# A change to a kernel

A Trainium2 kernel in raw Bass. Each change is traced through the code before it is run; then its result is given, and at the end why.

## The kernel

This version passes the check below. Parts that the changes do not touch are left out, as marked.

~~~python
from contextlib import ExitStack
import concourse.bass as bass
from concourse import mybir
F32 = mybir.dt.float32
I32 = mybir.dt.int32
BF16 = mybir.dt.bfloat16
ALU = mybir.AluOpType
ACT = mybir.ActivationFunctionType
AX = mybir.AxisListType
P = 128
SHIFTS = (0, -32, -16, -4, -1, 1, 4, 16, 32)
HALO = 32
BIG = 1e30
EPS = 1e-5
def decoder(nc, x, ctx_in, w_qkv, w_out, w_r, w_k, w_v, mu_r, mu_k, gate_w, value_w, gamma, beta,
            in_pat, proc_w, proc_v, out_w, out_pat, out, wave_d, wave_r, upto=99):
    B, L, D = x.shape
    TOK = B * L
    NT = TOK // P
    NG = 4
    G = TOK // NG
    TB = L // P
    S = ctx_in.shape[1]
    SB_ = S - P
    HEADS, HD, SEG, DIL, BLK = 16, 16, 512, 8, 64
    KEYS = SEG // DIL
    NPAIR = HEADS // 2
    NSH = len(SHIFTS)
    W = 64
    C = L // W
    SKEW = 2
    T = S + SKEW * (C - 1)
    NIN, NPROC, NOUT, DPV = in_pat.shape[0], proc_w.shape[0], out_w.shape[0], proc_v.shape[1]
    KIN, KPROC, KOUT = max(NIN // 8, 64), max(NPROC // 8, 32), max(NOUT // 8, 64)
    with ExitStack() as top:
        block_stack = ExitStack()
        def sb(stack, name, shape, dt=F32):
            return stack.enter_context(nc.sbuf_tensor(name, shape, dt))
        def sem(name):
            return top.enter_context(nc.semaphore(name))
        X = sb(top, "X", [P, NT, D])
        XT = [sb(top, f"XT{i}", [P, 2, TOK]) for i in range(2)]
        ident = sb(top, "ident", [P, P])
        ones = sb(top, "ones", [P, P])
        nhalf = sb(top, "nhalf", [P, 4])
        nhalves = sb(top, "nhalves", [P, P])
        aah = sb(top, "aah", [P, 3])
        bigt = sb(top, "bigt", [P, C * B * T * W // P // 16])
        res = sb(top, "res", [P, 2, 4, D])
# ... lines 50 to 96 left out
        VW = L + 2 * HALO
        gs = sb(mix_mem, "gs", [P, 4, G])
        pr = sb(mix_mem, "pr", [P, 4, G])
        Vh = sb(mix_mem, "Vh", [P, 2, B, VW])
        acc = sb(mix_mem, "acc", [P, 2, 2, G])
        y2 = sb(mix_mem, "y2", [P, 4, D])
        mix_mem.close()
        a_mem.close()
        b_mem = ExitStack()
        Rc = sb(b_mem, "Rc", [P, 3, L + 1])
        Rp = sb(b_mem, "Rp", [P, 3, L + 1])
        iota2 = sb(b_mem, "iota2", [P, L])
        iotaf = sb(b_mem, "iotaf", [1, 2 * L])
        Zi = sb(b_mem, "Zi", [P, 3, 2 * L], I32)
        zrow = sb(b_mem, "zrow", [1, B, S + 1])
        zcol = sb(b_mem, "zcol", [P, 4, 2])
        w_mem = ExitStack()
        Drow = sb(w_mem, "Drow", [P, 3, L])
        Dw = sb(w_mem, "Dw", [64, T, W])
        RING = 64
        Rw = sb(w_mem, "Rw", [64, RING, W + 1])
        TC = T // 4
        Mw = sb(w_mem, "Mw", [64, 2, W])
        w_mem.close()
        p_mem = ExitStack()
        tmpa = sb(p_mem, "tmpa", [P, L])
        tmpb = sb(p_mem, "tmpb", [P, L])
        Zf = sb(p_mem, "Zf", [P, L])
        Pm = sb(p_mem, "Pm", [P, 4, L])
        owT = sb(p_mem, "owT", [P, NOUT])
        pv = sb(p_mem, "pv", [P, NPROC // P, DPV])
        op = sb(p_mem, "op", [P, NOUT // P, D])
        pwt_a = sb(p_mem, "pwt_a", [P, 3, NIN])
        p_mem.close()
        b_mem.close()
# ... lines 132 to 137 left out
        before = sb(c_mem, "before", [P, P])
        after = sb(c_mem, "after", [P, P])
        ones_h = sb(c_mem, "ones_h", [P, P], BF16)
        row = sb(c_mem, "row", [P, B, NIN])
        row2 = sb(c_mem, "row2", [P, NPROC])
        krow = sb(c_mem, "krow", [P, NIN])
        CR = 4
# ... lines 145 to 159 left out
        PW = len(pwt)
        c_mem.close()
        PS = top.enter_context(nc.psum_tensor("PS", [P, 8, 512], F32))
        TP = [PS[:, i, :] for i in range(2)]
        M = [PS[:, 2 + i, :] for i in range(6)]
        ld_wq, ld_ws, ld_wg, ld_ctx, ld_vec = (sem(n) for n in ("ld_wq", "ld_ws", "ld_wg", "ld_ctx", "ld_vec"))
        ld_x = [sem(f"ld_x{g}") for g in range(NG)]
        consts = sem("consts")
        tp_done, tp_out = sem("tp_done"), sem("tp_out")
        dv = sem("dv")
        q_mm, q_sb, k_mm, k_sb, v_mm, v_sb = (sem(n) for n in ("q_mm", "q_sb", "k_mm", "k_sb", "v_mm", "v_sb"))
        s_mm, s_sub, w_exp, nd_mm, o_sb = (sem(n) for n in ("s_mm", "s_sub", "w_exp", "nd_mm", "o_sb"))
        par_ok = sem("par_ok")
        NL = range(1, 7)
        pm = [None] + [sem(f"pm{n}") for n in NL]
        rs = [None] + [sem(f"rs{n}") for n in NL]
        vr = [None] + [sem(f"vr{n}") for n in NL]
        sd = [None] + [sem(f"sd{n}") for n in NL]
        xo = [None] + [sem(f"xo{n}") for n in NL]
        iv, isd = sem("iv"), sem("isd")
        l_mm, l_mx, l_exp = sem("l_mm"), sem("l_mx"), sem("l_exp")
        mix_sb, r_mm, r_sb, kk_mm, kk_rel, kk_sb = (sem(n) for n in ("mix_sb", "r_mm", "r_sb", "kk_mm", "kk_rel", "kk_sb"))
        vv_mm, vv_sb, halo, g_mm, g_sig, g_mul, acc_sb, at_mm, at_rd = (
            sem(n) for n in ("vv_mm", "vv_sb", "halo", "g_mm", "g_sig", "g_mul", "acc_sb", "at_mm", "at_rd"))
        wt_half, k_free, c_zero, big_ok = sem("wt_half"), sem("k_free"), sem("c_zero"), sem("big_ok")
        sq_sb, ah_sb, d_mm, d_sq, d_rt, dw_fill, big_st = (
            sem(n) for n in ("sq_sb", "ah_sb", "d_mm", "d_sq", "d_rt", "dw_fill", "big_st"))
        dw_st = [sem(f"dw_st{b}") for b in range(B)]
        dw_ld = [sem(f"dw_ld{c}") for c in range(4)]
        w_init, w_min, w_row, w_edge = (sem(n) for n in ("w_init", "w_min", "w_row", "w_edge"))
        rw_st = [sem(f"rw_st{i}") for i in range(-(-T // 16))]
        rrA_ld, rrB_ld, pad_ok, z_ok, io_f, z_mm, p_ok = (
            sem(n) for n in ("rrA_ld", "rrB_ld", "pad_ok", "z_ok", "io_f", "z_mm", "p_ok"))
        chased = [sem(f"chased{b}") for b in range(B)]
        ld_ip, ld_ow, ld_pv, ld_op = sem("ld_ip"), sem("ld_ow"), sem("ld_pv"), sem("ld_op")
        ld_pw = [sem(f"ld_pw{i}") for i in range(6)]
        pw_used = sem("pw_used")
        ow_t, ow_sb, a_mm, a_gelu, m_ok, bc_mm, bc_out, row2_free, kept_ok = (
            sem(n) for n in ("ow_t", "ow_sb", "a_mm", "a_gelu", "m_ok", "bc_mm", "bc_out", "row2_free", "kept_ok"))
        cmp_ok, rank_mm, p_pre, p_act, c_ok, e_arg, e_ok, wt_ok, tot_mm, agg_ok, oa_mm, oa_act, kc_mm, ko_ok, f_mm = (
# ... lines 200 to 204 left out
        TP_E = TP_X1 + NT
# ... lines 206 to 208 left out
        TP_IP = TP_X4 + NT
        TP_X5 = TP_IP + NIN // P
        SIDE = [range(0, 4), range(4, 9), range(9, 14), range(14, 19), range(19, 24), range(24, 28), range(28, 32), range(0)]
        NP_ = NPROC // P
        NQ = NIN // P
        assert NOUT == NIN
        def items(g):
            return [("new", 4 * g + j) for j in range(4)] + [("old", h) for h in range(g)]
        ITEMS = [(g, it) for g in range(4) for it in items(g)]
        OPS = [4 if kind == "old" else 2 if q % 4 == 3 else 3 for _, (kind, q) in ITEMS]
        ROWS = ([("in", 0, g) for g in range(4)] + [("in", 1, g) for g in range(3)] + [("proc", 0, g) for g in range(2)]
                + [("in", 1, 3)] + [("out", 0, g) for g in range(4)] + [("proc", 1, g) for g in range(2)]
                + [("out", 1, g) for g in range(4)])
        BEHIND = {u: [] for u in range(B * NQ)}
# ... lines 223 to 227 left out
                todo = [("rank", b, i) for i, (g_, _) in enumerate(ITEMS) if g_ == g]
                for k in range(4):
                    part = todo[2 * k:2 * k + 2]
                    BEHIND.setdefault(4 * n + 6 + k, [])
                    BEHIND[4 * n + 6 + k] += part
        PROC_AT = 29
        STEP = 16
        STORES = {}
        for t0 in range(0, T, STEP):
            n = min(T, t0 + STEP) - t0
            STORES[t0] = 2 * B if (t0 + 1) % RING + n > RING else B
        def stored(eng, t):
            eng.wait_ge(rw_st[t // STEP], 16 * STORES[t // STEP * STEP])
        block = block_stack.enter_context(nc.Block())
        def rows(w):
            return w.rearrange("(r p) c -> p r c", p=P)
        @block.sync
        def _(sp):
# ... lines 246 to 248 left out
            for g in range(NG):
                sp.dma_start(X[:, 4 * g:4 * g + 4, :], xt[:, 4 * g:4 * g + 4, :]).then_inc(ld_x[g], 16)
            sp.wait_ge(c_zero, 1)
            for b in range(B):
                sp.dma_start(ctxA[b][:, :], ctx_in[b, 0:P, :]).then_inc(ld_ctx, 16)
                sp.dma_start(ctxB[b][0:SB_, :], ctx_in[b, P:S, :]).then_inc(ld_ctx, 16)
                sp.dma_start(ctxBB[32 * b:32 * b + SB_, :], ctx_in[b, P:S, :]).then_inc(ld_ctx, 16)
            for n, w in enumerate((w_out, w_r, w_k, w_v, value_w)):
                sp.dma_start(raws[:, 2 * n:2 * n + 2, :], rows(w)).then_inc(ld_ws, 16)
# ... lines 258 to 272 left out
            def skewed(dram, b, i0, n):
                return bass.AP(tensor=dram.tensor, offset=dram.offset + b * C * T * W + i0 * W,
                               ap=[[W, n], [(T + SKEW) * W, C], [1, W]])
            def chunks(ap):
                return ap.rearrange("p (c w) -> p c w", w=W)
# ... lines 278 to 294 left out
            for t0 in list(range(0, T, STEP)):
                t1 = min(T, t0 + STEP)
                sp.wait_ge(w_row, t1)
                for b in range(B):
# ... lines 299 to 302 left out
                    if n0 < t1 - t0:
                        sp.dma_start(wave_r[b * C:(b + 1) * C, t0 + n0:t1, :],
                                     Rw[32 * b + 1:32 * b + 1 + C, 0:t1 - t0 - n0, 1:W + 1]).then_inc(rw_st[t0 // STEP], 16)
                if t0 < tA <= t1:
                    for s0 in range(0, t1, STEP):
                        sp.wait_ge(rw_st[s0 // STEP], 16 * STORES[s0])
                    sp.wait_ge(pad_ok, 6)
                    for b in range(B):
                        sp.dma_start(chunks(Rc[:, b, 1:L + 1]), skewed(wave_r, b, 0, P)).then_inc(rrA_ld, 16)
                        sp.dma_start(chunks(Rp[1:P, b, 1:L + 1]), skewed(wave_r, b, 0, P - 1)).then_inc(rrA_ld, 16)
            for s0 in range(0, T, STEP):
                sp.wait_ge(rw_st[s0 // STEP], 16 * STORES[s0])
            for b in range(B):
                q0 = 32 * b
                sp.dma_start(chunks(Rc[q0:q0 + SB_, 2, 1:L + 1]), skewed(wave_r, b, P, SB_)).then_inc(rrB_ld, 16)
                sp.dma_start(chunks(Rp[q0:q0 + SB_, 2, 1:L + 1]), skewed(wave_r, b, P - 1, SB_)).then_inc(rrB_ld, 16)
            if upto <= 5:
                sp.wait_ge(xo[5], NT)
                sp.dma_start(ot, X[:, :, :]).then_inc(out_st, 16)
                sp.wait_ge(out_st, 16)
                return
            sp.dma_start(pv[:, :, :], rows(proc_v)).then_inc(ld_pv, 16)
            sp.dma_start(op[:, :, :], rows(out_pat)).then_inc(ld_op, 16)
            for n in range(B * NP_):
                if n == 3:
                    sp.wait_ge(pm[5], NT)
                if n >= PW:
                    sp.wait_ge(pw_used, n - PW + 1)
                sp.dma_start(pwt[n % PW], rows(proc_w)[:, n % NP_, :]).then_inc(ld_pw[n % PW], 16)
            for g in range(NG):
                sp.wait_ge(xo[6], 4 * g + 4)
                sp.dma_start(ot[:, 4 * g:4 * g + 4, :], X[:, 4 * g:4 * g + 4, :]).then_inc(out_st, 16)
            sp.wait_ge(out_st, 16 * NG)
        def walk_back(eng, copy, b):
            z = 2 * (L - 1)
            for i in range(S - 1, -1, -1):
                if i == S - 1:
                    eng.wait_ge(z_ok, 1)
                if i == P - 1:
                    eng.wait_ge(z_ok, 2 + b)
                q = i if i < P else 32 * b + i - P
                z = eng.value_load(Zi[q:q + 1, b if i < P else 2, bass.ds(z, 1)], min_val=0, max_val=2 * L - 1)
                copy(zrow[:, b, i:i + 1], iotaf[:, bass.ds(z, 1)]).then_inc(chased[b], 1)
        @block.gpsimd
        def _(pool):
            nc.gpsimd.memset(ctxBB[:, :], 0.0).then_inc(c_zero, 1)
            nc.gpsimd.memset(ident[:, :], 0.0).then_inc(consts, 1)
            nc.gpsimd.memset(ones[:, :], 1.0).then_inc(consts, 1)
            nc.gpsimd.memset(nhalf[:, :], -0.5).then_inc(consts, 1)
            nc.gpsimd.iota(pidx[:, :], pattern=[[0, 1]], base=0, channel_multiplier=1).then_inc(consts, 1)
            nc.gpsimd.memset(vbd[:, :, :, :, :], 0.0).then_inc(consts, 1)
            nc.gpsimd.memset(halves[:, :, :], 0.0).then_inc(consts, 1)
            pool.wait_ge(consts, 6)
            nc.gpsimd.affine_select(out=ident[:, :], in_=ident[:, :], compare_op=ALU.not_equal, fill=1.0, base=0,
                                    pattern=[[-1, P]], channel_multiplier=1).then_inc(consts, 1)
            for h in range(2):
                pool.wait_ge(consts, 7 + h)
                nc.gpsimd.memset(halves[64 * h:64 * h + 64, h, :], 1.0).then_inc(consts, 1)
            pool.wait_ge(consts, 9)
            nc.gpsimd.memset(nhalves[:, :], -0.5).then_inc(consts, 1)
            nc.gpsimd.memset(bigt[:, :], BIG).then_inc(big_ok, 1)
            def inv_std(seen, made, g):
                pool.wait_ge(seen, g + 1)
                nc.gpsimd.tensor_tensor(rstd[:, 4 * g:4 * g + 4], ve[:, 4 * g:4 * g + 4], nhalf[:, :], ALU.pow).then_inc(made, 1)
            for n in range(1, min(3, upto) + 1):
# ... lines 368 to 374 left out
            if upto < 5:
                return
            pool.wait_ge(xo[4], NT)
            for c in range(4):
                nc.gpsimd.memset(Dw[:, TC * c:TC * (c + 1), :], BIG).then_inc(dw_fill, 1)
            nc.gpsimd.memset(Rc[:, :, 0:1], BIG).then_inc(pad_ok, 1)
            nc.gpsimd.memset(Rp[:, :, 0:1], BIG).then_inc(pad_ok, 1)
            nc.gpsimd.memset(Rp[0:1, 0, 1:L + 1], BIG).then_inc(pad_ok, 1)
            nc.gpsimd.memset(Rp[0:1, 1, 1:L + 1], BIG).then_inc(pad_ok, 1)
            nc.gpsimd.memset(Rc[:, 2, 1:L + 1], BIG).then_inc(pad_ok, 1)
            nc.gpsimd.memset(Rp[:, 2, 1:L + 1], BIG).then_inc(pad_ok, 1)
            nc.gpsimd.memset(zcol[:, :, :], BIG).then_inc(pad_ok, 1)
            nc.gpsimd.iota(Zi[:, 2, 0:L], pattern=[[2, L]], base=0, channel_multiplier=0).then_inc(io_f, 1)
            nc.gpsimd.iota(Zi[0:1, 0, :], pattern=[[1, 2 * L]], base=0, channel_multiplier=0).then_inc(io_f, 1)
            nc.gpsimd.memset(zrow[:, :, S:S + 1], float(2 * (L - 1))).then_inc(io_f, 1)
            pool.wait_ge(io_f, 3)
            nc.gpsimd.tensor_copy(iota2[:, :], Zi[:, 2, 0:L]).then_inc(io_f, 1)
            nc.gpsimd.tensor_copy(iotaf[:, :], Zi[0:1, 0, :]).then_inc(io_f, 1)
            pool.wait_ge(io_f, 5)
            walk_back(pool, nc.gpsimd.tensor_copy, 1)
            for g in range(NG):
                inv_std(vr[5], sd[5], g)
            if upto < 6:
                return
            pool.wait_ge(pm[5], NT)
            nc.gpsimd.memset(before[:, :], 1.0).then_inc(c_ok, 1)
            nc.gpsimd.memset(after[:, :], 1.0).then_inc(c_ok, 1)
            nc.gpsimd.memset(ones_h[:, :], 1.0).then_inc(c_ok, 1)
            pool.wait_ge(c_ok, 3)
            nc.gpsimd.affine_select(out=before[:, :], in_=before[:, :], compare_op=ALU.is_gt, fill=0.0, base=0,
                                    pattern=[[-1, P]], channel_multiplier=1).then_inc(c_ok, 1)
            nc.gpsimd.affine_select(out=after[:, :], in_=after[:, :], compare_op=ALU.is_gt, fill=0.0, base=0,
                                    pattern=[[1, P]], channel_multiplier=-1).then_inc(c_ok, 1)
            for g in range(NG):
                inv_std(vr[6], sd[6], g)
        @block.scalar
        def _(act):
            def pair(i):
                return TP[i % 2][:, 0:2 * P].rearrange("p (k c) -> p k c", k=2)
            def tp_copy(i, dst, n=P):
                act.wait_ge(tp_done, i + 1)
                nc.scalar.copy(dst, pair(i)[:, :, 0:n]).then_inc(tp_out, 1)
            def x_copy(first, buf, t):
                tp_copy(first + t, XT[buf][:, :, P * t:P * t + P])
# ... lines 419 to 484 left out
            for g in range(NG + 1):
                if g < NG:
                    for t in range(4 * g, 4 * g + 4):
                        x_copy(TP_X4, 0, t)
                    act.wait_ge(tp_out, TP_X4 + 4 * g + 4)
                    for k in range(2):
                        nc.scalar.activation(XT[1][:, k, G * g:G * g + G], XT[0][:, k, G * g:G * g + G], ACT.Square).then_inc(sq_sb, 1)
                if g >= 1:
                    b, h = (g - 1) // 2, (g - 1) % 2
                    for r in range(2):
# ... lines 495 to 497 left out
                        dst = Drow[q0:q0 + n, k, G * h:G * h + G]
                        act.wait_ge(d_mm, u + 1)
                        nc.scalar.activation(dst, M[u % 4][q0:q0 + n, :], ACT.Relu, scale=-1.0, bias=aah[q0:q0 + n, k:k + 1]).then_inc(d_sq, 1)
                        act.wait_ge(d_sq, u + 1)
                        nc.scalar.activation(dst, dst, ACT.Sqrt, scale=2.0).then_inc(d_rt, 1)
            for r in range(NIN // P):
                tp_copy(TP_IP + r, ipT[:, :, P * r:P * r + P])
            act.wait_ge(io_f, 5)
            walk_back(act, nc.scalar.copy, 0)
            if upto < 6:
                return
            for t in range(TB):
                x_copy(TP_X5, 1, t)
            def row_copy(what):
                s = ROWS.index(what)
                kind, b, g = what
                act.wait_ge(bc_mm, s + 1)
                if kind == "out":
                    act.wait_ge(kept_ok, b + 1)
                if kind == "proc" and b:
                    act.wait_ge(row2_free, b)
                dst = row2[:, 512 * g:512 * g + 512] if kind == "proc" else row[:, b, 512 * g:512 * g + 512]
                nc.scalar.copy(dst, TP[0]).then_inc(bc_out, 1)
            def proc_gelu(b):
                act.wait_ge(p_pre, b + 1)
                nc.scalar.activation(pact[:, :], pacc[:, :], ACT.Gelu).then_inc(p_act, 1)
            def behind(job):
                if job[0] == "turn":
                    x_copy(TP_X5, 1, job[1])
                elif job[0] == "row":
                    row_copy(job[1])
            def proc_exp(b):
                act.wait_ge(e_arg, b + 1)
                nc.scalar.activation(pex[:, :], pact[:, :], ACT.Exp, bias=sc[:, 1:2]).then_inc(e_ok, 1)
            def out_gelu(b):
                act.wait_ge(oa_mm, b + 1)
                nc.scalar.activation(oact[:, b, :], TP[1][:, 16:16 + NQ], ACT.Gelu).then_inc(oa_act, 1)
# ... lines 535 to 558 left out
        def _(pe):
            def turn(i, lo, hi, n=P):
                if i >= 2:
                    pe.wait_ge(tp_out, i - 1)
                nc.tensor.transpose(TP[i % 2][0:lo.shape[1], 0:n], lo, ident[0:n, 0:n])
                nc.tensor.transpose(TP[i % 2][0:hi.shape[1], P:P + n], hi, ident[0:n, 0:n]).then_inc(tp_done, 1)
            def turn_tile(i, src, n=P):
                turn(i, src[:, 0:P], src[:, P:2 * P], n)
            def accumulate(dst, parts, sem_=None):
                for i, (a, b_) in enumerate(parts):
                    last = nc.tensor.matmul(dst, a, b_, start=i == 0, stop=i == len(parts) - 1)
                if sem_ is not None:
                    last.then_inc(sem_, 1)
# ... lines 572 to 642 left out
            def turn_x(first, n):
                for t in range(NT):
                    pe.wait_ge(xo[n], t + 1)
                    turn_tile(first + t, X[:, t, :])
# ... lines 647 to 705 left out
            def turn_mixed(g):
                pe.wait_ge(acc_sb, 2 * g + 2)
                pe.wait_ge(at_rd, 4 * g) if g else None
                for j in range(4):
                    for c in range(2):
                        c0 = 256 * (j % 2) + P * c
                        last = nc.tensor.transpose(M[4 + j // 2][:, c0:c0 + P], acc[:, g % 2, c, P * j:P * j + P], ident[:, :])
                    last.then_inc(at_mm, 1)
# ... lines 714 to 728 left out
            for g in range(NG + 1):
# ... lines 730 to 733 left out
                if g >= 1:
                    b, h = (g - 1) // 2, g - 1
                    pe.wait_ge(sq_sb, 2 * g)
                    for r in range(2):
                        u = 2 * (g - 1) + r
                        pe.wait_ge(*((d_sq, u - 3) if u >= 4 else (g_sig, NG * 2 * NSH)))
                        q0, n = (0, P) if r == 0 else (32 * b, SB_)
                        cols = slice(0, P) if r == 0 else slice(P, S)
# ... lines 742 to 748 left out
            pe.wait_ge(d_sq, 2 * NG)
            for k in range(4):
                for j in range(4):
                    last = nc.tensor.transpose(M[2 + k][:, P * j:P * j + P], owraw[:, 4 * k + j, :], ident[:, :])
                last.then_inc(ow_t, 1)
            for b in range(B):
                pe.wait_ge(chased[b], S)
                pe.wait_ge(io_f, 3)
                for n, (i0, cnt_) in enumerate(((0, P), (P, SB_))):
                    q0 = 0 if n == 0 else 32 * b
                    for e in range(2):
                        last = nc.tensor.matmul(M[b][q0:q0 + cnt_, 2 * n + e:2 * n + e + 1], zrow[:, b, i0 + e:i0 + e + cnt_],
                                                ones[0:1, 0:1], start=True, stop=True)
                last.then_inc(z_mm, 1)
            for t in range(NT):
                b, c0 = t // TB, P * (t % TB)
                pe.wait_ge(p_ok, 2 * b + 2)
                if t >= 4:
                    pe.wait_ge(rs[5], t - 3)
                else:
                    pe.wait_ge(ow_sb, 4)
                accumulate(M[2 + t % 4][:, 0:D], [(Pm[:, b, c0:c0 + P], ctxA[b][:, :]), (Pm[:, 2 + b, c0:c0 + P], ctxBB[:, :])], pm[5])
            if upto < 6:
                return
            def turn_x5(t):
                pe.wait_ge(xo[5], t + 1)
                turn_tile(TP_X5 + t, X[:, t, :])
# ... lines 776 to 819 left out
            def behind(job):
                if job[0] == "turn":
                    turn_x5(job[1])
                elif job[0] == "row":
                    make_row(job[1])
                else:
                    rank(job[1], job[2])
            def chosen(b):
                pe.wait_ge(wt_ok, b + 1)
                nc.tensor.matmul(TP[1][:, 0:NP_], ones[:, :], wt[:, :], start=True, stop=True)
                for r in range(NP_):
                    last = nc.tensor.matmul(TP[1][:, 8:9], pv[:, r, :], wt[:, r:r + 1], start=r == 0, stop=r == NP_ - 1)
                last.then_inc(tot_mm, 1)
            def out_product(b):
                pe.wait_ge(agg_ok, b + 1)
                for q in range(NQ):
                    last = nc.tensor.matmul(TP[1][:, 16 + q:17 + q], owT[:, P * q:P * q + P], agg[:, :], start=True, stop=True)
                last.then_inc(oa_mm, 1)
            def rank_group(c, g):
                for i, (g_, _) in enumerate(ITEMS):
                    if g_ == g:
                        rank(c, i)
            def kept_columns(b):
                pe.wait_ge(kept_ok, 2 + b + 1)
                pe.wait_ge(oa_act, 2)
                for q in range(NQ):
                    last = nc.tensor.transpose(TP[1][:, 32 + q:33 + q], krow[0:1, P * q:P * q + P], ident[0:1, 0:1])
                last.then_inc(kc_mm, 1)
            def output(b):
                pe.wait_ge(ko_ok, b + 1)
                for q in range(NQ):
                    a = kept[:, q:q + 1]
                    last = nc.tensor.matmul(M[b][:, 0:D], bass.AP(tensor=a.tensor, offset=a.offset, ap=[a.ap[0], [0, P]]),
                                            op[:, q, :], start=q == 0, stop=q == NQ - 1)
                last.then_inc(f_mm, 1)
# ... lines 855 to 897 left out
        def _(dve):
            steps = [0]
            def tick(ins):
                ins.then_inc(dv, 1)
                steps[0] += 1
            def settle(but=0):
                dve.wait_ge(dv, steps[0] - but)
            V = nc.vector
            def moments(src, seen, g):
                for j in range(4):
                    tick(V.bn_stats(stat[:, j, :], src(j)))
                settle()
                for j in range(4):
                    tick(V.bn_aggr(mv[:, 4 * g + j, :], stat[:, j, :]))
                settle()
                V.tensor_scalar(ve[:, 4 * g:4 * g + 4], mv[:, 4 * g:4 * g + 4, 1], EPS, None, ALU.add).then_inc(seen, 1)
            def norm(n, g, summed):
                if g >= 2:
                    dve.wait_ge(xo[n], 4 * g - 4)
                elif g == 0 and n >= 2:
                    dve.wait_ge(xo[n - 1], NT)
                for j in range(4):
                    summed(4 * g + j, res[:, g % 2, j, :]).then_inc(rs[n], 1)
                dve.wait_ge(rs[n], 4 * g + 4)
                moments(lambda j: res[:, g % 2, j, :], vr[n], g)
            def apply(n, g):
                dve.wait_ge(sd[n], g + 1)
                for j in range(4):
                    t = 4 * g + j
                    V.tensor_scalar(X[:, t, :], res[:, g % 2, j, :], mv[:, t, 0:1], rstd[:, t:t + 1],
                                    ALU.subtract, ALU.mult).then_inc(xo[n], 1)
            def plus_x(n):
                def summed(t, dst):
                    dve.wait_ge(pm[n], t + 1)
                    return V.tensor_tensor(dst, M[t % 4][:, 0:D], X[:, t, :], ALU.add)
                return summed
# ... lines 934 to 990 left out
                    def summed(s, dst):
                        dve.wait_ge(pm[2], s + 1)
                        tick(V.reciprocal(rsum[:, s:s + 1], ssum[:, s:s + 1]))
                        settle()
                        return V.scalar_tensor_tensor(out=dst, in0=M[s % 4][:, 0:D], scalar=rsum[:, s:s + 1], in1=X[:, s, :], op0=ALU.mult, op1=ALU.add)
# ... lines 996 to 1024 left out
            def gated(t, dst):
                dve.wait_ge(pm[3], t + 1)
                tick(V.tensor_tensor(dst, M[t % 4][:, 0:D], rgate[:, t, :], ALU.mult))
                settle()
                return V.tensor_tensor(dst, dst, X[:, t, :], ALU.add)
# ... lines 1030 to 1043 left out
            def halos(b):
                dve.wait_ge(vv_sb, 4 * b + 4)
                for c in range(2):
                    V.tensor_copy(Vh[:, c, b, 0:HALO], Vh[:, c, b, L:L + HALO]).then_inc(halo, 1)
                    V.tensor_copy(Vh[:, c, b, HALO + L:], Vh[:, c, b, HALO:2 * HALO]).then_inc(halo, 1)
                dve.wait_ge(halo, 4 * b + 4)
            def mixed_norm(g):
                dve.wait_ge(at_mm, 4 * g + 4)
                def at(j):
                    return M[4 + j // 2][:, 256 * (j % 2):256 * (j % 2) + 256]
# ... lines 1054 to 1094 left out
            for t in range(T):
# ... lines 1096 to 1098 left out
                if t >= 1:
                    dve.wait_ge(w_row, t)
                V.tensor_tensor(Mw[:, t % 2, :], Rw[:, prev, 0:W], Rw[:, prev, 1:W + 1], ALU.min).then_inc(w_min, 1)
                if t >= 1:
                    if t + 1 >= RING:
# ... lines 1104 to 1106 left out
                if t >= 2:
                    dve.wait_ge(w_edge, t - 1)
                if t >= RING:
                    stored(dve, t - RING)
                V.tensor_tensor_scan(Rw[:, cur, 1:W + 1], Mw[:, t % 2, :], Dw[:, t, :], Rw[:, cur, 0:1] if t else 0.0,
                                     ALU.min, ALU.add).then_inc(w_row, 1)
            dve.wait_ge(pad_ok, 7)
            dve.wait_ge(io_f, 5)
            dve.wait_ge(w_row, T)
            for n, k in enumerate((2, 0, 1)):
                dve.wait_ge(*((rrB_ld, 64) if k == 2 else (rrA_ld, 64)))
                tick(V.tensor_tensor(tmpa[:, :], Rp[:, k, 0:L], Rp[:, k, 1:L + 1], ALU.min))
                tick(V.tensor_tensor(tmpb[:, :], Rp[:, k, 0:L], Rp[:, k, 1:L + 1], ALU.is_le))
                settle()
                tick(V.tensor_tensor(tmpa[:, :], Rc[:, k, 0:L], tmpa[:, :], ALU.is_ge))
                tick(V.tensor_tensor(tmpb[:, :], iota2[:, :], tmpb[:, :], ALU.subtract))
                settle()
                tick(V.tensor_tensor(tmpa[:, :], tmpa[:, :], tmpb[:, :], ALU.mult))
                settle()
                if n:
                    dve.wait_ge(z_ok, n)
                tick(V.tensor_tensor_scan(Zf[:, :], tmpa[:, :], tmpa[:, :], 0.0, ALU.max, ALU.max))
                settle()
                zf = Zf[:, :]
                V.tensor_copy(Zi[:, k, :].rearrange("p (c e) -> p c e", e=2),
                              bass.AP(tensor=zf.tensor, offset=zf.offset, ap=[zf.ap[0], zf.ap[1], [0, 2]])).then_inc(z_ok, 1)
            def warped(t, dst):
                dve.wait_ge(pm[5], t + 1)
                return V.tensor_tensor(dst, M[2 + t % 4][:, 0:D], X[:, t, :], ALU.add)
            for k in range(4):
                dve.wait_ge(ow_t, k + 1)
                V.tensor_copy(owT[:, 512 * k:512 * k + 512], M[2 + k]).then_inc(ow_sb, 1)
            for b in range(B):
                dve.wait_ge(z_mm, b + 1)
                tick(V.tensor_copy(zcol[:, b, :], M[b][:, 0:2]))
                tick(V.tensor_copy(zcol[32 * b:32 * b + SB_, 2 + b, :], M[b][32 * b:32 * b + SB_, 2:4]))
                settle()
                for k in (b, 2 + b):
                    if b or k > 1:
                        dve.wait_ge(p_ok, 2 * b + (1 if k > 1 else 0))
                    tick(V.tensor_scalar(tmpa[:, :], iota2[:, :], zcol[:, k, 0:1], None, ALU.is_ge))
                    settle()
                    V.scalar_tensor_tensor(out=Pm[:, k, :], in0=iota2[:, :], scalar=zcol[:, k, 1:2], in1=tmpa[:, :],
                                           op0=ALU.is_le, op1=ALU.mult).then_inc(p_ok, 1)
            for g in range(NG):
                norm(5, g, warped)
# ... lines 1153 to 1176 left out
            def row_ready(what):
                dve.wait_ge(bc_out, ROWS.index(what) + 1)
            def inputs(b, g):
                mean(b, g)
                row_ready(("in", b, g))
                compare(mact[:, b, :], row[:, b, :], g)
            def mean(b, g):
                dve.wait_ge(a_gelu, 2 * (NQ * b + 4 * g + 4))
                m = mact[:, b, 4 * g:4 * g + 4]
                tick(V.tensor_tensor(m, acts[:, b, 4 * g:4 * g + 4, 0], acts[:, b, 4 * g:4 * g + 4, 1], ALU.add))
                settle()
                V.tensor_scalar(m, m, 1.0 / L, None, ALU.mult).then_inc(m_ok, 1)
                dve.wait_ge(m_ok, 4 * b + g + 1)
            def keep(c, b, n, K):
                dve.wait_ge(rank_mm, len(ITEMS) * (c + 1))
                V.scalar_tensor_tensor(out=krow[0:n, :], in0=PS[0:n, 4:8, :].rearrange("p a b -> p (a b)"), scalar=float(K),
                                       in1=row[0:n, b, :], op0=ALU.is_lt, op1=ALU.mult).then_inc(kept_ok, 1)
                dve.wait_ge(kept_ok, c + 1)
# ... lines 1195 to 1230 left out
            def weights(b):
                dve.wait_ge(e_ok, b + 1)
                V.tensor_tensor(wt[:, :], pex[:, :], msk[:, :], ALU.mult).then_inc(wt_ok, 1)
            def aggregate(b):
                dve.wait_ge(tot_mm, b + 1)
                tick(V.tensor_reduce(sc[:, 2:3], TP[1][:, 0:NP_], AX.X, ALU.add))
                settle()
                tick(V.reciprocal(sc[:, 2:3], sc[:, 2:3]))
                settle()
                V.tensor_scalar(agg[:, :], TP[1][:, 8:9], sc[:, 2:3], None, ALU.mult).then_inc(agg_ok, 1)
            def out_group(b, g):
                row_ready(("out", b, g))
                compare(oact[:, b, :], row[:, b, :], g)
            def out_kept(b):
                keep(2 + b, b, 1, KOUT)
                dve.wait_ge(kc_mm, b + 1)
                V.tensor_copy(kept[:, :], TP[1][:, 32:32 + NQ]).then_inc(ko_ok, 1)
            def last_norm(b, g):
                if g == 0:
                    dve.wait_ge(f_mm, b + 1)
                norm(6, 2 * b + g, lambda t, dst: V.tensor_tensor(dst, M[b][:, 0:D], X[:, t, :], ALU.add))
# ... lines 1252 to 1291 left out
_INS = ["x", "ctx_1024", "L0_attn_Wqkv", "L0_attn_Wout", "L0_ffn_W_r", "L0_ffn_W_k", "L0_ffn_W_v", "L0_ffn_mu_r",
        "L0_ffn_mu_k", "L1_attn_gate_W", "L1_attn_value_W", "L1_attn_gamma", "L1_attn_beta", "L1_ffn_input_patterns",
        "L1_ffn_process_input_weights", "L1_ffn_process_values", "L1_ffn_output_input_weights", "L1_ffn_output_patterns"]
def build(nc, arrays_of, upto=99):
    args = [nc.dram_tensor(f"in_{n}", a.shape, F32, kind="ExternalInput").ap() for n, a in arrays_of.items()]
    out = nc.dram_tensor("out_0", arrays_of["x"].shape, F32, kind="ExternalOutput").ap()
    T = arrays_of["ctx_1024"].shape[1] + 2 * (arrays_of["x"].shape[1] // 64 - 1)
    C = arrays_of["x"].shape[1] // 64
    wave = [nc.dram_tensor(n, (2 * C, T, 64), F32, kind="Internal").ap() for n in ("wave_d", "wave_r")]
    decoder(nc, *args, out, *wave, upto=upto)
def kernel(**inputs):
    import numpy as np
    from concourse import bacc
    from concourse.bass_utils import run_bass_kernel_spmd
    nc = bacc.Bacc("TRN2", target_bir_lowering=False, num_devices=1)
    arrays = {n: np.ascontiguousarray(inputs[n]) for n in _INS}
    build(nc, arrays)
    r = run_bass_kernel_spmd(nc, [{f"in_{n}": a for n, a in arrays.items()}], core_ids=[0])
    return r.results[0]["out_0"]
~~~

## The check

Each version is built for the chip and then run in the instruction-level simulator with its race detector on. The run must end, and the outputs must be finite and agree with the reference within bounds. A version can fail by a data race, a semaphore race, a deadlock, NaN or inf, wrong values, a read of memory that it has not written, or a refusal by the build. The simulator fills memory that was never written with NaN and refuses most reads of bytes that still belong to an earlier tile.

## Change 1, to the kernel above

~~~diff
--- before.py
+++ after.py
@@ -40,7 +40,8 @@
             return top.enter_context(nc.semaphore(name))
         X = sb(top, "X", [P, NT, D])
         XT = [sb(top, f"XT{i}", [P, 2, TOK]) for i in range(2)]
-        ident = sb(top, "ident", [P, P])
+        identx = sb(top, "identx", [P, P + 1])
+        ident = identx[:, 0:P]
         ones = sb(top, "ones", [P, P])
         nhalf = sb(top, "nhalf", [P, 4])
         nhalves = sb(top, "nhalves", [P, P])
@@ -103,13 +104,17 @@
         mix_mem.close()
         a_mem.close()
         b_mem = ExitStack()
-        Rc = sb(b_mem, "Rc", [P, 3, L + 1])
-        Rp = sb(b_mem, "Rp", [P, 3, L + 1])
+        RR = sb(b_mem, "RR", [P, 2, 3, L + 1])
+        Rc = RR[:, 0, :, :]
+        Rp = RR[:, 1, :, :]
+        Zs = sb(b_mem, "Zs", [P, 3, L + 1])
         iota2 = sb(b_mem, "iota2", [P, L])
         iotaf = sb(b_mem, "iotaf", [1, 2 * L])
-        Zi = sb(b_mem, "Zi", [P, 3, 2 * L], I32)
+        Zi = sb(b_mem, "Zi", [P, 3, L], I32)
         zrow = sb(b_mem, "zrow", [1, B, S + 1])
         zcol = sb(b_mem, "zcol", [P, 4, 2])
+        en = sb(b_mem, "en", [P, 3])
+        yz = sb(b_mem, "yz", [P, 3])
         w_mem = ExitStack()
         Drow = sb(w_mem, "Drow", [P, 3, L])
         Dw = sb(w_mem, "Dw", [64, T, W])
@@ -121,8 +126,8 @@
         p_mem = ExitStack()
         tmpa = sb(p_mem, "tmpa", [P, L])
         tmpb = sb(p_mem, "tmpb", [P, L])
-        Zf = sb(p_mem, "Zf", [P, L])
-        Pm = sb(p_mem, "Pm", [P, 4, L])
+        Zf = sb(p_mem, "Zf", [P, 3, L])
+        Pm = RR[:, :, :, :].rearrange("p a k l -> p (a k l)")[:, 0:4 * L].rearrange("p (k l) -> p k l", k=4)
         owT = sb(p_mem, "owT", [P, NOUT])
         pv = sb(p_mem, "pv", [P, NPROC // P, DPV])
         op = sb(p_mem, "op", [P, NOUT // P, D])
@@ -169,7 +174,6 @@
         dv = sem("dv")
         q_mm, q_sb, k_mm, k_sb, v_mm, v_sb = (sem(n) for n in ("q_mm", "q_sb", "k_mm", "k_sb", "v_mm", "v_sb"))
         s_mm, s_sub, w_exp, nd_mm, o_sb = (sem(n) for n in ("s_mm", "s_sub", "w_exp", "nd_mm", "o_sb"))
-        par_ok = sem("par_ok")
         NL = range(1, 7)
         pm = [None] + [sem(f"pm{n}") for n in NL]
         rs = [None] + [sem(f"rs{n}") for n in NL]
@@ -181,15 +185,17 @@
         mix_sb, r_mm, r_sb, kk_mm, kk_rel, kk_sb = (sem(n) for n in ("mix_sb", "r_mm", "r_sb", "kk_mm", "kk_rel", "kk_sb"))
         vv_mm, vv_sb, halo, g_mm, g_sig, g_mul, acc_sb, at_mm, at_rd = (
             sem(n) for n in ("vv_mm", "vv_sb", "halo", "g_mm", "g_sig", "g_mul", "acc_sb", "at_mm", "at_rd"))
-        wt_half, k_free, c_zero, big_ok = sem("wt_half"), sem("k_free"), sem("c_zero"), sem("big_ok")
+        wt_half, c_zero, big_ok = sem("wt_half"), sem("c_zero"), sem("big_ok")
         sq_sb, ah_sb, d_mm, d_sq, d_rt, dw_fill, big_st = (
             sem(n) for n in ("sq_sb", "ah_sb", "d_mm", "d_sq", "d_rt", "dw_fill", "big_st"))
         dw_st = [sem(f"dw_st{b}") for b in range(B)]
         dw_ld = [sem(f"dw_ld{c}") for c in range(4)]
         w_init, w_min, w_row, w_edge = (sem(n) for n in ("w_init", "w_min", "w_row", "w_edge"))
-        rw_st = [sem(f"rw_st{i}") for i in range(-(-T // 16))]
+        rw_st = [sem(f"rw_st{i}") for i in range(8)]
         rrA_ld, rrB_ld, pad_ok, z_ok, io_f, z_mm, p_ok = (
             sem(n) for n in ("rrA_ld", "rrB_ld", "pad_ok", "z_ok", "io_f", "z_mm", "p_ok"))
+        zf_ok, en_mm, y_ok = sem("zf_ok"), sem("en_mm"), sem("y_ok")
+        zs_ld = [sem(f"zs_ld{k}") for k in range(3)]
         chased = [sem(f"chased{b}") for b in range(B)]
         ld_ip, ld_ow, ld_pv, ld_op = sem("ld_ip"), sem("ld_ow"), sem("ld_pv"), sem("ld_op")
         ld_pw = [sem(f"ld_pw{i}") for i in range(6)]
@@ -231,7 +237,7 @@
                     BEHIND.setdefault(4 * n + 6 + k, [])
                     BEHIND[4 * n + 6 + k] += part
         PROC_AT = 29
-        STEP = 16
+        STEP = T // 8
         STORES = {}
         for t0 in range(0, T, STEP):
             n = min(T, t0 + STEP) - t0
@@ -321,6 +327,10 @@
                 sp.dma_start(ot, X[:, :, :]).then_inc(out_st, 16)
                 sp.wait_ge(out_st, 16)
                 return
+            for n, k in enumerate((0, 2, 1)):
+                sp.wait_ge(zf_ok, n + 1)
+                sp.wait_ge(pad_ok, 10)
+                sp.dma_start(Zs[1:P, k, 1:L + 1], Zf[0:P - 1, k, :]).then_inc(zs_ld[k], 16)
             sp.dma_start(pv[:, :, :], rows(proc_v)).then_inc(ld_pv, 16)
             sp.dma_start(op[:, :, :], rows(out_pat)).then_inc(ld_op, 16)
             for n in range(B * NP_):
@@ -334,19 +344,20 @@
                 sp.dma_start(ot[:, 4 * g:4 * g + 4, :], X[:, 4 * g:4 * g + 4, :]).then_inc(out_st, 16)
             sp.wait_ge(out_st, 16 * NG)
         def walk_back(eng, copy, b):
-            z = 2 * (L - 1)
-            for i in range(S - 1, -1, -1):
+            at = L - 1
+            for i in range(S - 1, -1, -2):
                 if i == S - 1:
                     eng.wait_ge(z_ok, 1)
                 if i == P - 1:
                     eng.wait_ge(z_ok, 2 + b)
                 q = i if i < P else 32 * b + i - P
-                z = eng.value_load(Zi[q:q + 1, b if i < P else 2, bass.ds(z, 1)], min_val=0, max_val=2 * L - 1)
-                copy(zrow[:, b, i:i + 1], iotaf[:, bass.ds(z, 1)]).then_inc(chased[b], 1)
+                z = eng.value_load(Zi[q:q + 1, b if i < P else 2, bass.ds(at, 1)], min_val=0, max_val=2 * (L - 1))
+                copy(zrow[:, b, i - 1:i], iotaf[:, bass.ds(z, 1)]).then_inc(chased[b], 1)
+                at = z // 2
         @block.gpsimd
         def _(pool):
             nc.gpsimd.memset(ctxBB[:, :], 0.0).then_inc(c_zero, 1)
-            nc.gpsimd.memset(ident[:, :], 0.0).then_inc(consts, 1)
+            nc.gpsimd.memset(identx[:, :], 0.0).then_inc(consts, 1)
             nc.gpsimd.memset(ones[:, :], 1.0).then_inc(consts, 1)
             nc.gpsimd.memset(nhalf[:, :], -0.5).then_inc(consts, 1)
             nc.gpsimd.iota(pidx[:, :], pattern=[[0, 1]], base=0, channel_multiplier=1).then_inc(consts, 1)
@@ -384,13 +395,17 @@
             nc.gpsimd.memset(Rc[:, 2, 1:L + 1], BIG).then_inc(pad_ok, 1)
             nc.gpsimd.memset(Rp[:, 2, 1:L + 1], BIG).then_inc(pad_ok, 1)
             nc.gpsimd.memset(zcol[:, :, :], BIG).then_inc(pad_ok, 1)
-            nc.gpsimd.iota(Zi[:, 2, 0:L], pattern=[[2, L]], base=0, channel_multiplier=0).then_inc(io_f, 1)
-            nc.gpsimd.iota(Zi[0:1, 0, :], pattern=[[1, 2 * L]], base=0, channel_multiplier=0).then_inc(io_f, 1)
+            nc.gpsimd.memset(yz[:, :], 0.0).then_inc(pad_ok, 1)
+            nc.gpsimd.memset(Zs[:, :, 0:1], 0.0).then_inc(pad_ok, 1)
+            nc.gpsimd.memset(Zs[0:1, :, 1:L + 1], 0.0).then_inc(pad_ok, 1)
+            nc.gpsimd.iota(Zi[:, 2, :], pattern=[[2, L]], base=0, channel_multiplier=0).then_inc(io_f, 1)
+            nc.gpsimd.iota(Zi[0:1, 0:2, :], pattern=[[1, 2 * L]], base=0, channel_multiplier=0).then_inc(io_f, 1)
             nc.gpsimd.memset(zrow[:, :, S:S + 1], float(2 * (L - 1))).then_inc(io_f, 1)
-            pool.wait_ge(io_f, 3)
-            nc.gpsimd.tensor_copy(iota2[:, :], Zi[:, 2, 0:L]).then_inc(io_f, 1)
-            nc.gpsimd.tensor_copy(iotaf[:, :], Zi[0:1, 0, :]).then_inc(io_f, 1)
-            pool.wait_ge(io_f, 5)
+            nc.gpsimd.memset(zrow[:, :, 0:S], 0.0).then_inc(io_f, 1)
+            pool.wait_ge(io_f, 4)
+            nc.gpsimd.tensor_copy(iota2[:, :], Zi[:, 2, :]).then_inc(io_f, 1)
+            nc.gpsimd.tensor_copy(iotaf[:, :], Zi[0:1, 0:2, :].rearrange("p a b -> p (a b)")).then_inc(io_f, 1)
+            pool.wait_ge(io_f, 6)
             walk_back(pool, nc.gpsimd.tensor_copy, 1)
             for g in range(NG):
                 inv_std(vr[5], sd[5], g)
@@ -502,7 +517,7 @@
                         nc.scalar.activation(dst, dst, ACT.Sqrt, scale=2.0).then_inc(d_rt, 1)
             for r in range(NIN // P):
                 tp_copy(TP_IP + r, ipT[:, :, P * r:P * r + P])
-            act.wait_ge(io_f, 5)
+            act.wait_ge(io_f, 6)
             walk_back(act, nc.scalar.copy, 0)
             if upto < 6:
                 return
@@ -752,13 +767,22 @@
                     last = nc.tensor.transpose(M[2 + k][:, P * j:P * j + P], owraw[:, 4 * k + j, :], ident[:, :])
                 last.then_inc(ow_t, 1)
             for b in range(B):
-                pe.wait_ge(chased[b], S)
-                pe.wait_ge(io_f, 3)
-                for n, (i0, cnt_) in enumerate(((0, P), (P, SB_))):
-                    q0 = 0 if n == 0 else 32 * b
+                pe.wait_ge(chased[b], S // 2)
+                pe.wait_ge(io_f, 6)
+                pe.wait_ge(ow_sb, 4)
+                parts = ((0, 0, P, b), (32 * b, P, SB_, 2))
+                for n, (q0, i0, cnt_, _) in enumerate(parts):
+                    last = nc.tensor.matmul(M[b][q0:q0 + cnt_, n:n + 1], zrow[:, b, i0 + 1:i0 + 1 + cnt_], ones[0:1, 0:1],
+                                            start=True, stop=True)
+                last.then_inc(en_mm, 1)
+                pe.wait_ge(y_ok, 2 * b + 2)
+                for n, (q0, i0, cnt_, k) in enumerate(parts):
                     for e in range(2):
-                        last = nc.tensor.matmul(M[b][q0:q0 + cnt_, 2 * n + e:2 * n + e + 1], zrow[:, b, i0 + e:i0 + e + cnt_],
-                                                ones[0:1, 0:1], start=True, stop=True)
+                        c = 4 + 2 * n + e
+                        nc.tensor.matmul(M[b][q0:q0 + cnt_, c:c + 1], zrow[:, b, i0 + e:i0 + e + cnt_], ones[0:1, 0:1],
+                                         start=True, stop=False)
+                        last = nc.tensor.matmul(M[b][q0:q0 + cnt_, c:c + 1], identx[:, q0 + e:q0 + e + cnt_],
+                                                yz[:, k:k + 1], start=False, stop=True)
                 last.then_inc(z_mm, 1)
             for t in range(NT):
                 b, c0 = t // TB, P * (t % TB)
@@ -1110,26 +1134,38 @@
                     stored(dve, t - RING)
                 V.tensor_tensor_scan(Rw[:, cur, 1:W + 1], Mw[:, t % 2, :], Dw[:, t, :], Rw[:, cur, 0:1] if t else 0.0,
                                      ALU.min, ALU.add).then_inc(w_row, 1)
-            dve.wait_ge(pad_ok, 7)
-            dve.wait_ge(io_f, 5)
+            dve.wait_ge(pad_ok, 10)
+            dve.wait_ge(io_f, 6)
             dve.wait_ge(w_row, T)
+            for n, k in enumerate((0, 2, 1)):
+                dve.wait_ge(*((rrB_ld, 64) if k == 2 else (rrA_ld, 64)))
+                up, here = Rp[:, k, 0:L], Rc[:, k, 0:L]
+                tick(V.tensor_tensor(tmpa[:, :], up, Rp[:, k, 1:L + 1], ALU.min))
+                settle()
+                tick(V.tensor_tensor(up, up, Rp[:, k, 1:L + 1], ALU.is_gt))
+                tick(V.tensor_tensor(here, here, tmpa[:, :], ALU.is_ge))
+                settle(1)
+                if n:
+                    dve.wait_ge(zf_ok, n)
+                tick(V.scalar_tensor_tensor(out=tmpb[:, :], in0=up, scalar=-1.0, in1=iota2[:, :], op0=ALU.add, op1=ALU.add))
+                settle()
+                tick(V.tensor_tensor(tmpb[:, :], tmpb[:, :], here, ALU.mult))
+                settle()
+                V.tensor_tensor_scan(Zf[:, k, :], tmpb[:, :], tmpb[:, :], 0.0, ALU.max, ALU.max).then_inc(zf_ok, 1)
+            dve.wait_ge(zf_ok, 3)
             for n, k in enumerate((2, 0, 1)):
-                dve.wait_ge(*((rrB_ld, 64) if k == 2 else (rrA_ld, 64)))
-                tick(V.tensor_tensor(tmpa[:, :], Rp[:, k, 0:L], Rp[:, k, 1:L + 1], ALU.min))
-                tick(V.tensor_tensor(tmpb[:, :], Rp[:, k, 0:L], Rp[:, k, 1:L + 1], ALU.is_le))
-                settle()
-                tick(V.tensor_tensor(tmpa[:, :], Rc[:, k, 0:L], tmpa[:, :], ALU.is_ge))
-                tick(V.tensor_tensor(tmpb[:, :], iota2[:, :], tmpb[:, :], ALU.subtract))
-                settle()
-                tick(V.tensor_tensor(tmpa[:, :], tmpa[:, :], tmpb[:, :], ALU.mult))
-                settle()
+                dve.wait_ge(zs_ld[k], 16)
                 if n:
                     dve.wait_ge(z_ok, n)
-                tick(V.tensor_tensor_scan(Zf[:, :], tmpa[:, :], tmpa[:, :], 0.0, ALU.max, ALU.max))
-                settle()
-                zf = Zf[:, :]
-                V.tensor_copy(Zi[:, k, :].rearrange("p (c e) -> p c e", e=2),
-                              bass.AP(tensor=zf.tensor, offset=zf.offset, ap=[zf.ap[0], zf.ap[1], [0, 2]])).then_inc(z_ok, 1)
+                up, here = Rp[:, k, 0:L], Rc[:, k, 0:L]
+                tick(V.scalar_tensor_tensor(out=tmpa[:, :], in0=up, scalar=4.0 * L, in1=Zs[:, k, 0:L], op0=ALU.mult, op1=ALU.add))
+                settle()
+                tick(V.tensor_tensor(tmpb[:, :], tmpa[:, :], Zs[:, k, 1:L + 1], ALU.min))
+                settle()
+                tick(V.tensor_tensor(tmpa[:, :], tmpb[:, :], here, ALU.mult))
+                settle()
+                V.tensor_tensor_scan(Zi[:, k, :], tmpa[:, :], tmpa[:, :], 0.0, ALU.max, ALU.max).then_inc(z_ok, 1)
+            dve.wait_ge(z_ok, 3)
             def warped(t, dst):
                 dve.wait_ge(pm[5], t + 1)
                 return V.tensor_tensor(dst, M[2 + t % 4][:, 0:D], X[:, t, :], ALU.add)
@@ -1137,9 +1173,21 @@
                 dve.wait_ge(ow_t, k + 1)
                 V.tensor_copy(owT[:, 512 * k:512 * k + 512], M[2 + k]).then_inc(ow_sb, 1)
             for b in range(B):
+                dve.wait_ge(en_mm, b + 1)
+                parts = ((0, P, b, tmpa), (32 * b, 32 * b + SB_, 2, tmpb))
+                for n, (q0, q1, k, _) in enumerate(parts):
+                    tick(V.tensor_copy(en[q0:q1, k:k + 1], M[b][q0:q1, n:n + 1]))
+                settle()
+                for q0, q1, k, tmp in parts:
+                    tick(V.scalar_tensor_tensor(out=tmp[q0:q1, :], in0=iota2[q0:q1, :], scalar=en[q0:q1, k:k + 1], in1=Zf[q0:q1, k, :],
+                                                op0=ALU.is_le, op1=ALU.mult))
+                settle()
+                for q0, q1, k, tmp in parts:
+                    V.tensor_reduce(yz[q0:q1, k:k + 1], tmp[q0:q1, :], AX.X, ALU.max).then_inc(y_ok, 1)
+                dve.wait_ge(y_ok, 2 * b + 2)
                 dve.wait_ge(z_mm, b + 1)
-                tick(V.tensor_copy(zcol[:, b, :], M[b][:, 0:2]))
-                tick(V.tensor_copy(zcol[32 * b:32 * b + SB_, 2 + b, :], M[b][32 * b:32 * b + SB_, 2:4]))
+                tick(V.tensor_copy(zcol[:, b, :], M[b][:, 4:6]))
+                tick(V.tensor_copy(zcol[32 * b:32 * b + SB_, 2 + b, :], M[b][32 * b:32 * b + SB_, 6:8]))
                 settle()
                 for k in (b, 2 + b):
                     if b or k > 1:
~~~

### Trace

**Step 1. The hunks.**
- `identx` becomes [P, P+1], and `ident` is its view 0:P.
- `RR` [P,2,3,L+1] replaces Rc and Rp. `Zs`, `en` and `yz` are new, and `Zi` halves to [P,3,L].
- `Zf` grows to three planes, and `Pm` becomes a view of the first 4L elements of `RR`.
- `par_ok` and `k_free` go. `zf_ok`, `en_mm`, `y_ok` and three `zs_ld` arrive. `rw_st` becomes 8 semaphores and `STEP = T // 8`.
- sp gains three DMAs from Zf to Zs, shifted by one partition.
- `walk_back` moves two rows per hop.
- Pool: `identx` memset, three more `pad_ok`, one more `io_f`, reshaped iotas. act waits `io_f` 6.
- PE: per b, two `en` matmuls (M[b] columns 0, 1), then four accumulated pairs (columns 4 to 7).
- DVE: two backtrace loops, then `en`, `yz` and zcol from columns 4:8.

**Step 2. Sizes, identx.** Four groups of four tiles give TOK 2048 and L 1024, with B 2 and C 16. T is S + 30. The memset covers `identx`, so column P is 0, and affine_select puts ones in 0:P. The transposes read the same values through `ident`.

**Step 3. STEP.** Do eight `rw_st` suffice? `range(0, T, STEP)` gives eight chunks only if T divides by 8 (or nearly so); S is not printed. `TC = T // 4` filling Dw already asks for T divisible by 4, which makes S even. With T = 160, STEP is 20: chunks 0..19 to 140..159, indices 0 to 7. At t = 64 DVE waits on chunk 0, long since issued; at t = 124 it waits on chunk 3 (60..79). STEP stays under RING, so no cycle. Divisibility remains unproven.

**Step 4. First DVE loop.** k = 0: `tmpa` = min of adjacent Rp values, settled. Then `up` is overwritten by `is_gt` of Rp[j] and Rp[j+1]. Does the shifted overlap hurt? The write to j follows the read of j+1 in the stream, and the Trainium skill gives fp32 tensor_tensor no two-port mode, so the two halves are not walked at once. `settle(1)` covers `is_gt` before `up` is read; the next `settle()` covers `here`. tmpb = 2j − 1 + up equals the old 2j − is_le. For n ≥ 1 `dve.wait_ge(zf_ok, n)` protects tmpb from the earlier scan.

**Step 5. Zs.** sp waits `zf_ok` 1, 2, 3 for k = 0, 2, 1, the order in which DVE writes. `pad_ok` counts 7 + 3 = 10, so yz and both Zs memsets precede the DMA and DVE's reads. Partition 0 and column 0 are memset; the DMA writes the rest. The earlier `pad_ok` 6 still covers the first six Rc/Rp memsets. Each plane has its own `zs_ld[k]`.

**Step 6. Composition.** At an upward cell the value is min(4096 + Zs[j], Zs[j+1]) = Zs[j+1], the row above at column j, since Zs ≤ 2046. At a diagonal it is min(Zs[j], Zs[j+1]) = Zs[j], because Zf is a running maximum. The scan keeps the last exit. For k = 2, partition 32b (row 128) gets a wrong predecessor; is it read? With S even the walk visits S−1, ..., 129, 127, ..., 1. Row 128 is skipped, and row 129 takes partition 32b correctly.

**Step 7. walk_back.** First trip: `at` = 1023, writes zrow[S−2]. Then `at = z // 2`, at most 1023, inside Zi's L. i = 127 occurs, so `z_ok` 2 + b is taken. Last trip i = 1 writes zrow[0]. S/2 copies match `chased[b], S // 2`. The odd entries hold the memset 0 and zrow[S] holds 2046. `io_f` counts iota, iota, memset, memset, copy, copy = 6, so the memsets precede both walkers.

**Step 8. Filling odd rows.** en[p] = zrow[i+1] is right for odd i; even rows get 0. The masked maximum is Zf at column en/2. For even rows only column 0 counts: Rp pad BIG exceeds Rp[1], giving 0; row 0 gives −1, clipped to 0. Thus yz adds nothing to even rows. The shifted `identx` columns supply yz[q0+e+m]; column P is zero for row 128. At the end of part 2, partition 32b + SB_ is memset 0, or for SB_ = 32, b = 0, the untouched slot of b = 1.

**Step 9. PSUM.** Each start/stop pair closes before the next start. A start clears bits, not data, over the bank's quadrants, as the Trainium skill states, so earlier columns survive. PE waits `y_ok` 2b + 2 before rewriting M[b], after DVE read `en`; DVE reads 4:8 after `z_mm`. The b = 1 pass uses M[1]. yz column 2 is rewritten for b = 1 only after `en_mm` 2, past b = 0's reads. No bank conflict appears.

**Step 10. tmpa at b = 1.** Pm k = 2 reads tmpa with `p_ok` 2, and the new b = 1 write to tmpa precedes any `p_ok` wait. Is it ordered? Between them stand two ticked `en` copies and `settle()`. The Trainium skill calls the DVE queue strict FIFO, and completion of those later copies comes after the Pm read. Plausibly closed by that settle, though it is the thinnest order here. tmpb is covered by `dve.wait_ge(y_ok, 2 * b + 2)`.

**Step 11. Pm over RR.** 4096 elements cover Rc and most of Rp plane 0. `dve.wait_ge(z_ok, 3)` follows every reader. Later tensors of c_mem share this base. Pool waits `pm[5]`, sp waits it at n == 3, and PE's later transposes follow the pm[5] products in order. The p_mem tail (owT, pv, op, pwt_a) starts about 8 KiB lower, so c_mem must end below it; its sizes are partly left out, so this cannot be added up.

**Step 12. Operands, space, deadlock.** Scan output into int32 holds exact integers. The iota writes [1,2,L] with pattern [[1, 2L]], equal counts. The b_mem and w_mem total grows by tens of bytes and p_mem shrinks by 8 KiB. `ow_sb` 4 on PE follows `ow_t` issued earlier, and DVE copies owT before waiting `en_mm`, so no cycle forms.

**Step 13. Weighing.** No certain fault was found. Remaining doubts are the tmpa reuse, c_mem against the lowered owT, and T's divisibility. The riskiest new access is Pm written over RR, closed by `dve.wait_ge(z_ok, 3)`. A pass is forecast.

Verdict before the run: it passes the check (chance of passing: 73 in 100).

### Result

The version passed the check.

## Why change 1 passed

A near version failed with a data race:

~~~text
PsumBankConflict: PSUM bank conflict (core 0): PE WRITE(PS) and the earlier PE WRITE(PS) both use PSUM bank 3, partitions 32-63, and nothing orders them: the earlier instruction is PE instruction #865 and engine PE is only synchronized with PE instructions through #860. PSUM collision: two Tensor Engine matmuls from different row tiles (stationary operands at SBUF partitions 0 and 32, tiling mode 32x32) write the same PSUM bank quadrant (partitions 32-57 and 32-57) without ordering. The PE array runs different row tiles of one tiling mode concurrently; on trn2 this is NRT error 1004 (PSUM_COLLISION) at 4 or more fp32 columns per matmul and silently wrong sums at 1-2 columns.
[cut]
~~~

From that version to this one:

~~~diff
--- before.py
+++ after.py
@@ -330,5 +330,5 @@
             for n, k in enumerate((0, 2, 1)):
                 sp.wait_ge(zf_ok, n + 1)
-                sp.wait_ge(pad_ok, 9)
+                sp.wait_ge(pad_ok, 10)
                 sp.dma_start(Zs[1:P, k, 1:L + 1], Zf[0:P - 1, k, :]).then_inc(zs_ld[k], 16)
             sp.dma_start(pv[:, :, :], rows(proc_v)).then_inc(ld_pv, 16)
@@ -396,4 +396,5 @@
             nc.gpsimd.memset(Rp[:, 2, 1:L + 1], BIG).then_inc(pad_ok, 1)
             nc.gpsimd.memset(zcol[:, :, :], BIG).then_inc(pad_ok, 1)
+            nc.gpsimd.memset(yz[:, :], 0.0).then_inc(pad_ok, 1)
             nc.gpsimd.memset(Zs[:, :, 0:1], 0.0).then_inc(pad_ok, 1)
             nc.gpsimd.memset(Zs[0:1, :, 1:L + 1], 0.0).then_inc(pad_ok, 1)
@@ -781,6 +782,6 @@
                         nc.tensor.matmul(M[b][q0:q0 + cnt_, c:c + 1], zrow[:, b, i0 + e:i0 + e + cnt_], ones[0:1, 0:1],
                                          start=True, stop=False)
-                        last = nc.tensor.matmul(M[b][q0:q0 + cnt_, c:c + 1], identx[q0:q0 + cnt_, q0 + e:q0 + e + cnt_],
-                                                yz[q0:q0 + cnt_, k:k + 1], start=False, stop=True)
+                        last = nc.tensor.matmul(M[b][q0:q0 + cnt_, c:c + 1], identx[:, q0 + e:q0 + e + cnt_],
+                                                yz[:, k:k + 1], start=False, stop=True)
                 last.then_inc(z_mm, 1)
             for t in range(NT):
@@ -1134,5 +1135,5 @@
                 V.tensor_tensor_scan(Rw[:, cur, 1:W + 1], Mw[:, t % 2, :], Dw[:, t, :], Rw[:, cur, 0:1] if t else 0.0,
                                      ALU.min, ALU.add).then_inc(w_row, 1)
-            dve.wait_ge(pad_ok, 9)
+            dve.wait_ge(pad_ok, 10)
             dve.wait_ge(io_f, 6)
             dve.wait_ge(w_row, T)
~~~

The fragile place is the accumulated pair for the second part at `b = 1`, where `q0 = 32 * b` is 32. The first matmul has the stationary `zrow[:, b, ...]`, one row at SBUF partition 0. Its partner adds `yz` into the same column of `M[1]`, which is PSUM bank 3.

The near version took the partner's stationary from `identx[q0:q0 + cnt_, ...]`, so it started at partition 32. The message reports stationaries at partitions 0 and 32, mode 32x32, both writing bank 3, partitions 32-57. Likely the earlier one, #865, is that `zrow` matmul.

The rule comes from the message and from the Trainium skill's PSUM page: TensorE writes from different row tiles of one tiling mode into one bank and quadrant need ordering that program order does not give. At `b = 0` both stationaries start at partition 0.

This version uses `identx[:, q0 + e:q0 + e + cnt_]` with `yz[:, k:k + 1]`. The contraction spans all 128 partitions from 0, so the pair is no longer two row tiles of one mode. Zeros in `identx` drop unwanted rows. The `yz` memset supplies finite values on partitions that the column-2 reductions never write, and `dve.wait_ge(pad_ok, 10)` puts that memset before those reductions. Behaviour on a chip: not run.

The trace in hindsight. The pass was reached, but the deciding risk went unexamined. Step 9 ends "No bank conflict appears" from start/stop order and semaphores, without comparing the stationaries' start partitions.

Step 3 is false in "(or nearly so)": with `STEP = T // 8` any remainder gives at least a ninth chunk. The message's partitions 32-57 give SB_ 26, hence S 154, T 184 and STEP 23, exactly eight chunks, so that doubt closes. Steps 4 to 8, 10 and 12 recount correctly.

The run meets no fault from the `tmpa` reuse of step 10 or from the lowered `owT` of step 11. Step 11's c_mem sizes rest on left-out lines, and step 10's order is an inference from the FIFO queue.

To carry over. When matmuls accumulate into the same PSUM columns, compare the start partitions and row spans of their stationary operands; small ones of one tiling mode starting in different 32-row groups are different row tiles, which program order alone does not keep apart when they write one bank and quadrant. When such an operand is widened to all partitions, check that every added partition of the moving operand has been written.
